# A change to a kernel

A Trainium2 kernel in raw Bass. Each change is traced through the code before it is run; then its result is given, and at the end why.

## The inputs

From the reference program:

~~~python
kernel_name = 'mk_perceiver_d1_seqx_r2_18a80c'
~~~

The reference program's inputs, by name, type and shape:

~~~text
x: float32 [4, 128, 512]
ctx_768: float32 [4, 2048, 384]
L0_xattn_Wq: float32 [512, 512]
L0_xattn_bq: float32 [512]
L0_xattn_Wk: float32 [384, 512]
L0_xattn_bk: float32 [512]
L0_xattn_Wv: float32 [384, 512]
L0_xattn_bv: float32 [512]
L0_attn_W_dq: float32 [512, 128]
L0_attn_W_uq: float32 [128, 512]
L0_attn_q_ln_g: float32 [128]
L0_attn_q_ln_b: float32 [128]
L0_attn_W_dkv: float32 [512, 128]
L0_attn_W_ukv: float32 [128, 1024]
L0_attn_kv_ln_g: float32 [128]
L0_attn_kv_ln_b: float32 [128]
L0_attn_W_o: float32 [512, 512]
L0_ffn_gate_w: float32 [16, 512]
L0_ffn_bias_e: float32 [16]
L0_ffn_up_w: float32 [16, 256, 512]
L0_ffn_down_w: float32 [16, 512, 256]
L0_ffn_shared_up: float32 [1024, 512]
L0_ffn_shared_down: float32 [512, 1024]
~~~

## The kernel

This version passes the check below. Parts that the changes do not touch are left out, as marked.

~~~python
from contextlib import ExitStack
import math
import numpy as np
import concourse.bass as bass
from concourse import mybir
P = 128
F32 = mybir.dt.float32
F32R = mybir.dt.float32r
U8 = mybir.dt.uint8
I32 = mybir.dt.int32
ALU = mybir.AluOpType
ACT = mybir.ActivationFunctionType
AX = mybir.AxisListType
SHARED_BLOCKS = 4
def layer_program(nc, x, ctx_in, ctxT_in, wqT, wkT, wv, wd, wu, woT, experts, bq, bk, bv, gate, bias_e,
                  gammas_betas, out):
    NB, S, D = x.shape
    NKEY, TD = ctx_in.shape[1:]
    DC = D // P
    TC = TD // P
    CHUNK = 512
    KT = CHUNK // P
    NCH = NKEY // CHUNK
    G = NB * NCH
# ... lines 25 to 32 left out
    HALF = DC * IC * P
    T = NB * S
# ... lines 35 to 47 left out
    NW = 5
    W_V, W_D, W_O = range(2, NW)
    TDB = TD + 2
    assert S == P and HALF == IC * D and NE == GROUPS * PER and wd.shape[2] == 2 * P
    assert NB == 4 and HT == 4 and ROWS == 4 and NCH == KT == 4 and NSH == SHARED_BLOCKS
    with ExitStack() as es:
        def sb(name, shape, dt=F32):
            return es.enter_context(nc.sbuf_tensor(name, shape, dt))
        def at(name, shape, offset, dt=F32):
            return nc.alloc_sbuf_tensor_at(name, shape, dt, offset=offset)
        def f32(ap):
            return ap.bitcast(F32)
        def sem(name):
            return es.enter_context(nc.semaphore(name))
        ident = sb("ident", [P, P])
# ... lines 63 to 65 left out
        earlier = sb("earlier", [P, NE, NE])
        ones = sb("ones", [P, 1])
# ... lines 68 to 72 left out
        bq_s = sb("bq_s", [P, DC])
        bk_s = sb("bk_s", [P, DC])
        bq2 = sb("bq2", [P, DC, 2], F32R)
        bias4 = sb("bias4", [P, TC + 1])
# ... lines 77 to 82 left out
        res = sb("res", [P, NB, D])
# ... lines 84 to 86 left out
        xT_h = sb("xT_h", [P, DC, T], F32R)
        xT_l = sb("xT_l", [P, DC, T], F32R)
        raw_at = -(-nc.sbuf_base // 32) * 32
        raw = sb("raw", [P, 2, 2 * HALF])
# ... lines 91 to 100 left out
        wT = sb("wT", [P, 2, CHUNK])
# ... lines 102 to 117 left out
        ccol = sb("ccol", [P, NB])
# ... lines 119 to 124 left out
        RING_B, S_B, QK_B, WV_B, CT_B, W_B = ((RING + RING_T) * KT * TD * 4, 2 * NKEY * 4, 2 * TC * T * 4, 2 * TC * D * 4,
                                              4 * TC * CHUNK * 4, 4 * HALF * 4)
# ... lines 127 to 129 left out
        s_at = ring_at + RING_B
        qk_at = s_at + S_B
# ... lines 132 to 136 left out
        def wx_place(e):
            return wx_at + e * EXPERT_B
        ring = at("ring", [P, RING, KT, TD], ring_at)
        ring_T = at("ring_T", [P, RING_T, TC, CHUNK], ring_at + RING * KT * TD * 4)
# ... lines 141 to 146 stand in the diff
        cT = at("cT", [P, 2, 2, TC, CHUNK], ct_at, F32R)
        wo_w = at("wo_w", [P, 2, DC * D], ct_at + 2 * HALF * 4, F32R)
        UW = at("UW", [P, 4 * HALF], uw_at, F32R)
        DW = at("DW", [P, 4 * HALF], dw_at, F32R)
        wq_h, wq_l = UW[:, 0:2 * HALF], UW[:, 2 * HALF:4 * HALF]
        wk2 = at("wk2", [P, 2, DC, TDB], dw_at, F32R)
# ... lines 153 to 156 left out
        onorm = at("onorm", [P, TD], uw_at + 4 * 3 * HALF)
        cqn = at("cqn", [P, 2 * P], uw_at + 4 * (3 * HALF + TD))
        oT_h, oT_l = DW[:, 2 * HALF:2 * HALF + TD], DW[:, 2 * HALF + TD:2 * HALF + 2 * TD]
        aT_first = DW[:, 2 * HALF + 2 * TD:3 * HALF + 2 * TD].rearrange("p (i t) -> p i t", i=2)
# ... lines 161 to 210 left out
        after = [qk_at + QK_B]
# ... lines 212 to 240 left out
        x_rows = nc.dram_tensor("x_rows", (T, D), F32, kind="Internal").ap()
        y_rows = nc.dram_tensor("y_rows", (T * TOP_K + NG * P, D), F32, kind="Internal").ap()
        bank = [es.enter_context(nc.psum_tensor(f"bank{i}", [P, 512], F32)) for i in range(8)]
        x_in, small_in = [sem(f"x_in{b}") for b in range(NB)], sem("small_in")
        raw_in = [sem("raw_in0"), sem("raw_in1")]
        ctx_at = [sem(f"ctx_in{i}") for i in range(RING)]
        ctxT_at = [sem(f"ctxT_in{i}") for i in range(RING_T)]
        consts, numbers = sem("consts"), sem("numbers")
# ... lines 249 to 254 stand in the diff
        u_hi, u_lo, d_hi, d_lo = sem("u_hi"), sem("u_lo"), sem("d_hi"), sem("d_lo")
        var_ok, rstd_ok, xn_ok, xT_mm, xhi_ok, xlo_ok = (sem(n) for n in ("var_ok", "rstd_ok", "xn_ok", "xT_mm", "xhi_ok", "xlo_ok"))
        small_ok, wu_in = sem("small_ok"), sem("wu_in")
        bv_ok = sem("bv_ok")
        qk_mm, qkhi_ok, qklo_ok, c_mm, c_ok = (sem(n) for n in ("qk_mm", "qkhi_ok", "qklo_ok", "c_mm", "c_ok"))
        cThi_ok, cTlo_ok, s_mm, s_ok, xnb_ok, w_ok, wT_mm, wT_ok, o_mm, o_ok = (sem(n) for n in (
            "cThi_ok", "cTlo_ok", "s_mm", "s_ok", "xnb_ok", "w_ok", "wT_mm", "wT_ok", "o_mm", "o_ok"))
        oT_mm, oThi_ok, oTlo_ok, att_mm, down_mm, var2_ok, rstd2_ok, cqn_ok, cqT_mm, cf_ok = (sem(n) for n in (
            "oT_mm", "oThi_ok", "oTlo_ok", "att_mm", "down_mm", "var2_ok", "rstd2_ok", "cqn_ok", "cqT_mm", "cf_ok"))
        qkv_mm, qkv_ok, hs_mm, hnb_ok, exp_ok, hrd_ok, hw_ok, hwT_mm, hwT_ok, a_mm, ahi_ok, alo_ok, wo_mm, x2_ok = (sem(n) for n in (
            "qkv_mm", "qkv_ok", "hs_mm", "hnb_ok", "exp_ok", "hrd_ok", "hw_ok", "hwT_mm", "hwT_ok", "a_mm", "ahi_ok", "alo_ok", "wo_mm", "x2_ok"))
        lg_mm, rexp_ok, sel_ok, cnt_mm, cnt_ok, ent_ok, ent_mm, idx_ok = (sem(n) for n in (
            "lg_mm", "rexp_ok", "sel_ok", "cnt_mm", "cnt_ok", "ent_ok", "ent_mm", "idx_ok"))
        up_mm, relu_ok, sq_ok, g_ok, acc_mm, base_ok, y_out = (sem(n) for n in (
            "up_mm", "relu_ok", "sq_ok", "g_ok", "acc_mm", "base_ok", "y_out"))
        y_ok = [sem(f"y_ok{b}") for b in range(NB)]
        rows_out = [sem(f"rows_out{b}") for b in range(NB)]
        xs_in = [sem(f"xs_in{i}") for i in range(NXS)]
        wx_in = [sem(f"wx_in{g}") for g in range(GS)]
        ys_out = [sem(f"ys_out{i}") for i in range(NYS)]
        yr_in = [sem(f"yr_in{k}") for k in range(TOP_K)]
        xsT_mm, xsT_ok, hs_up, hs_ok, hsT_mm, hsT_ok, ys_mm, ys_ok = (sem(n) for n in (
            "xsT_mm", "xsT_ok", "hs_up", "hs_ok", "hsT_mm", "hsT_ok", "ys_mm", "ys_ok"))
        up_copied, down_copied, up_third, down_third = sem("up_copied"), sem("down_copied"), sem("up_third"), sem("down_third")
        u_lo_pool, d3_in = sem("u_lo_pool"), sem("d3_in")
        zeros_out, token_ok, ylo_ok, end_mm = (sem(n) for n in ("zeros_out", "token_ok", "ylo_ok", "end_mm"))
        dve_link, pool_link = sem("dve_link"), sem("pool_link")
        IN_SLOT = (2, 1)
        NSMALL = 5
        def tok(b):
            return slice(b * S, (b + 1) * S)
        LAG = 5
        POST = NCH - 1 + LAG + 1
        U_STEP = POST + 4
        UNITS = NB * ROWS
        WO_STEP = U_STEP + ROWS - 1 + 3
        STEPS = WO_STEP + NCH * (NB - 1) + 3
        B_S, B_W, B_O, B_POST, B_A = 2, 3, 4, 5, 7
        B_ACC, B_UP = (1, B_O, B_A, B_S), ((B_POST, 0), (6, B_W))
        def rows_bank(b):
            return 1 if b < NB // 2 else B_S
        FIRST = 2
        HT_TOK = T // 2
        UP_SPLIT, DOWN_SPLIT = (25, 26), (28, 30)
        UP_STEP = ((26, 27), (28, 28))
        DOWN_STEP = ((30, 31), (31, 32))
        B_XT, B_H, B_HT, B_Y = (0, B_POST), (6, B_W), (1, B_O), (B_A, B_S)
        def half_bank(e, h):
# ... lines 303 to 310 stand in the diff
            b, r = divmod(step - first, NCH)
            return b if r == 0 and 0 <= b < NB else None
        def unit_at(step, lag):
            u = step - U_STEP - lag
            return u if 0 <= u < UNITS else None
        order = sorted([(POST + 1 + NCH * b, "middle", b) for b in range(NB)] +
                       [(WO_STEP + 1 + NCH * b, "last", b) for b in range(NB)])
        norm_no = {(kind, b): NB + i for i, (_, kind, b) in enumerate(order)}
# ... lines 319 to 322 left out
        def last_user(g, q):
            n = copy_no(g, q) - NC
            return GS + n // (NQ - 1) if n >= 0 else None
# ... lines 326 to 338 stand in the diff
                    sp.wait_ge(o_mm, g - RING + 1)
                src = ctx_in[b, c * CHUNK:(c + 1) * CHUNK, :].rearrange("(p k) t -> p k t", k=KT)
                sp.dma_start(ring[:, g % RING], src).then_inc(ctx_at[g % RING], 16)
            def load_chunk_T(g):
                if g >= RING_T:
                    sp.wait_ge(cTlo_ok, TC * (g - RING_T + 1))
                sp.dma_start(ring_T[:, g % RING_T], ctxT_in[g].rearrange("p (t n) -> p t n", t=TC)).then_inc(ctxT_at[g % RING_T], 16)
            def load_item(n, src, cols):
                sp.dma_start(raw[:, n % 2, 0:cols], src.rearrange("p c n -> p (c n)")).then_inc(raw_in[n % 2], 16)
# ... lines 348 to 355 left out
            load_item(W_V, wv, TC * D)
# ... lines 357 to 370 left out
            def load_expert(e):
                n = 2 * HALF if e < NSH - 1 else HALF
                sp.dma_start(raw[:, e % 2, 0:n], experts[e, :, 0:n]).then_inc(raw_in[e % 2], 16)
# ... lines 374 to 379 left out
            sp.wait_ge(o_mm, G)
# ... lines 381 to 413 left out
            for b in range(NB):
                sp.wait_ge(y_ok[b], 1)
                sp.dma_start(out[b], res[:, b, :]).then_inc(y_out, 16)
            sp.wait_ge(y_out, 16 * NB)
        @block.gpsimd
        def _(pool):
            nc.gpsimd.memset(ident[:], 0.0).then_inc(pool_link, 1)
# ... lines 421 to 424 left out
            nc.gpsimd.memset(ones[:], 1.0)
            pool.wait_ge(pool_link, 3)
            nc.gpsimd.affine_select(out=ident[:], in_=ident[:], compare_op=ALU.not_equal, fill=1.0, base=0,
# ... lines 428 to 435 left out
            numbers_of(own_row, [[SLOT, NE]])
            numbers_of(filled, [[SLOT, MORE]], SLOT)
            numbers_of(place_no, [[1, TOP_K]]).then_inc(numbers, 1)
# ... lines 439 to 449 stand in the diff
                if (b := batch_at(step, POST + 2)) is not None:
                    pool.wait_ge(var2_ok, b + 1)
                    nc.gpsimd.tensor_tensor(rstd2[:, b, :], var2[:, b, :], mhalf[:, 0:2], ALU.pow).then_inc(rstd2_ok, 1)
                if (u := unit_at(step, 1)) is not None:
# ... lines 454 to 456 left out
                    rd = hrd[:, b, r * HT:(r + 1) * HT].unsqueeze(2).to_broadcast([P, HT, P])
                    nc.gpsimd.tensor_tensor(w3, w3, rd, ALU.mult).then_inc(hw_ok, 1)
                if (b := batch_at(step, WO_STEP)) is not None:
                    n = norm_no["last", b]
                    inverse_root(n)
                    pool.wait_ge(xn_ok, n + 1)
                    nc.gpsimd.dma_start(x_rows[tok(b), :], xn[:, n % 2, :]).then_inc(rows_out[b], 16)
            pool.wait_ge(o_mm, G)
            numbers_of(token_no, [[1, T]])
# ... lines 466 to 470 left out
            nc.gpsimd.tensor_tensor(u_part(NSH - 1, 1), raw[:, 1, 0:HALF], f32(u_part(NSH - 1, 0)), ALU.subtract).then_inc(u_lo_pool, 1)
# ... lines 472 to 507 left out
        def _(act_e):
            copy = nc.scalar.copy
            def item_hi(n, dst, cols):
                act_e.wait_ge(raw_in[n % 2], 16 * (n // 2))
                copy(dst, raw[:, n % 2, 0:cols]).then_inc(w_hi, 1)
            def up_hi(e):
                act_e.wait_ge(raw_in[e % 2], (e // 2 + IN_SLOT[e % 2] + 1) * 16)
                copy(u_part(e, 0), raw[:, e % 2, 0:HALF]).then_inc(u_hi, 1)
            def down_hi(e):
                copy(d_part(e, 0), raw[:, e % 2, HALF:2 * HALF]).then_inc(d_hi, 1)
            def rows_hi(n, b, src):
                act_e.wait_ge(xT_mm, n + 1)
                copy(xT_h[:, :, tok(b)], src[:, :].rearrange("p (c t) -> p c t", c=DC)).then_inc(xhi_ok, 1)
            def chunk_hi(g, t):
                if t == 0:
                    act_e.wait_ge(ctxT_at[g % RING_T], 16 * (g // RING_T + 1))
                if g >= 2 and t == 0:
                    act_e.wait_ge(s_mm, g - 1)
                copy(cT[:, g % 2, 0, t, :], ring_T[:, g % RING_T, t, :]).then_inc(cThi_ok, 1)
# ... lines 527 to 538 left out
            def squares_half(e, h):
                k = FIRST * h + e + 1
                a = act[:, e, :, half(h)]
                act_e.wait_ge(up_mm, k)
                nc.scalar.activation(a, bank[half_bank(e, h)][:].rearrange("p (m t) -> p m t", m=IC), ACT.Relu).then_inc(relu_ok, 1)
                act_e.wait_ge(relu_ok, k)
                nc.scalar.activation(gh[:, e, :, half(h)], a, ACT.Square)
                nc.scalar.activation(a, a, ACT.Square).then_inc(sq_ok, 1)
            def query_key_hi(h):
# ... lines 548 to 569 stand in the diff
                w = sc[:, b % 2, c * CHUNK:(c + 1) * CHUNK]
                nc.scalar.activation(w, w, ACT.Exp, bias=xnb[:, b:b + 1], scale=XSCALE,
                                     accum_out=xden[:, NCH * b + c:NCH * b + c + 1]).then_inc(w_ok, 1)
            for step in range(1, STEPS):
                if (b := batch_at(step, WO_STEP)) is not None:
                    act_e.wait_ge(a_mm, b + 1)
                    copy(aT(b, 0), bank[B_A][:]).then_inc(ahi_ok, 1)
                    if b == NB - 1:
                        for e in range(FIRST, NSH):
# ... lines 579 to 585 stand in the diff
                        chunk_hi(step, 2)
                g = step - LAG
                if 0 <= g < G:
                    act_e.wait_ge(wT_mm, g + 1)
                    if g >= 2:
                        act_e.wait_ge(o_mm, g - 1)
                    copy(wT[:, g % 2, :], bank[B_W][:]).then_inc(wT_ok, 1)
                if (b := batch_at(step, POST)) is not None:
                    act_e.wait_ge(oT_mm, b + 1)
                    copy(oT_h, bank[B_POST][:, 0:TD]).then_inc(oThi_ok, 1)
                if U_STEP <= step < G:
                    chunk_hi(step, 2)
                for c in range(1, NCH):
                    if (b := batch_at(step, NCH + c)) is not None:
                        chunk_weights(b, c)
# ... lines 601 to 606 stand in the diff
                    if u >= ROWS:
                        act_e.wait_ge(a_mm, u // ROWS)
                    copy(hwT(u), bank[B_W][:]).then_inc(hwT_ok, 1)
                if (b := batch_at(step, POST + 3)) is not None:
                    for i in (1, 0):
                        act_e.wait_ge(qkv_mm, 3 * b + 2 - i)
                        nc.scalar.activation(qk_s[:, i, :], bank[(B_S, B_POST)[i]][:], ACT.Identity,
                                             scale=(HSCALE, 1.0)[i]).then_inc(qkv_ok, 1)
                if (b := batch_at(step, WO_STEP + 1)) is not None:
                    rows_hi(norm_no["last", b], b, bank[rows_bank(b)])
                if step == G + 1:
                    act_e.wait_ge(s_mm, G)
# ... lines 619 to 639 left out
                if (b := batch_at(step, POST + 2)) is not None:
                    act_e.wait_ge(cqT_mm, b + 1)
                    act_e.wait_ge(qkv_mm, 3 * b)
                    for i in range(2):
                        last = nc.scalar.activation(cf[:, i, :], bank[B_POST][:, i * P:(i + 1) * P], ACT.Identity,
                                                    bias=gb_s[:, i, 1:2], scale=gb_s[:, i, 0:1])
                    last.then_inc(cf_ok, 1)
                if (b := batch_at(step, POST + 3)) is not None:
                    act_e.wait_ge(qkv_mm, 3 * b + 3)
                    copy(v_s[:, b % 2, :], bank[B_S][:]).then_inc(qkv_ok, 1)
# ... lines 650 to 678 left out
            def copy_up(g, expert):
# ... lines 680 to 686 left out
                copy(up_copy[place(g, q)][:], WX[:, bass.ds(expert * (2 * HALF), HALF)]).then_inc(up_third, 1)
            def copy_down(g, expert):
# ... lines 689 to 693 left out
                copy(down_copy[place(g, q)][:], WX[:, bass.ds(expert * (2 * HALF) + HALF, HALF)]).then_inc(down_third, 1)
# ... lines 695 to 709 left out
        def _(dve):
            V_ = nc.vector
            links = [0]
            def link(ins):
                links[0] += 1
                ins.then_inc(dve_link, 1)
                dve.wait_ge(dve_link, links[0])
            def item_lo(n, hi, lo, cols):
                dve.wait_ge(w_hi, n - W_V + 1)
                V_.tensor_tensor(lo, raw[:, n % 2, 0:cols], f32(hi), ALU.subtract).then_inc(w_lo, 1)
            def up_lo(e):
                dve.wait_ge(u_hi, e + 1)
                V_.tensor_tensor(u_part(e, 1), raw[:, e % 2, 0:HALF], f32(u_part(e, 0)), ALU.subtract).then_inc(u_lo, 1)
            def down_lo(e):
                dve.wait_ge(d_hi, e + 1)
                V_.tensor_tensor(d_part(e, 1), raw[:, e % 2, HALF:2 * HALF], f32(d_part(e, 0)), ALU.subtract).then_inc(d_lo, 1)
            def moments(n, b):
                link(V_.bn_stats(stats[:, n, :], res[:, b, :]))
                link(V_.bn_aggr(mv[:, n, :], stats[:, n, :]))
                V_.tensor_scalar(var[:, n:n + 1], mv[:, n, 1:2], EPS, None, ALU.add).then_inc(var_ok, 1)
            def normalise(n, b):
                if n >= 2:
                    dve.wait_ge(xT_mm, n - 1)
                    kind, before = order[n - 2 - NB][1:] if n - 2 >= NB else ("first", 0)
                    if kind == "last":
                        dve.wait_ge(rows_out[before], 16)
                dve.wait_ge(rstd_ok, n + 1)
                V_.tensor_scalar(xn[:, n % 2, :], res[:, b, :], mv[:, n, 0:1], rstd[:, n:n + 1],
                                 ALU.subtract, ALU.mult).then_inc(xn_ok, 1)
            def rows_lo(n, b, src):
                dve.wait_ge(xhi_ok, n + 1)
                V_.tensor_tensor(xT_l[:, :, tok(b)], src[:, :].rearrange("p (c t) -> p c t", c=DC),
                                 f32(xT_h[:, :, tok(b)]), ALU.subtract).then_inc(xlo_ok, 1)
# ... lines 743 to 756 left out
            def gated(e):
                for m in range(IC):
                    dve.wait_ge(sq_ok, IC * e + m + 1)
                    V_.tensor_tensor(inner(gl, gl2, e, m), act[:, e % 2, m, :], f32(inner(gh, gh2, e, m)), ALU.subtract).then_inc(g_ok, 1)
            def gated_half(e, h):
                dve.wait_ge(sq_ok, FIRST * h + e + 1)
                V_.tensor_tensor(gl[:, e, :, half(h)], act[:, e, :, half(h)], f32(gh[:, e, :, half(h)]), ALU.subtract).then_inc(g_ok, 1)
# ... lines 764 to 812 left out
            def rows_of_groups():
# ... lines 814 to 828 left out
                V_.tensor_tensor(r_pos[:], r_pos[:], own, ALU.add).then_inc(cnt_ok, 1)
# ... lines 830 to 848 left out
            def group_entries():
                dve.wait_ge(ent_mm, 1)
                V_.tensor_copy(s_cw[:], bank[B_POST][:, NG:2 * NG])
                link(V_.tensor_copy(s_ent[:], bank[B_POST][:, 0:NG]))
                V_.tensor_scalar(s_int[:], s_ent[:], 1.0, 0.0, ALU.subtract, ALU.max)
                link(V_.scalar_tensor_tensor(out=s_free[:], in0=s_ent[:], scalar=0.0, in1=spare_row[:], op0=ALU.is_equal, op1=ALU.mult))
                V_.tensor_scalar(s_token[:], s_ent[:, NG - NL:NG], 0.0, -float(T), ALU.is_equal, ALU.mult)
                V_.tensor_scalar(from_row[:], s_int[:], 2, None, ALU.logical_shift_right)
                V_.scalar_tensor_tensor(out=to_row[:], in0=s_ent[:], scalar=1.0, in1=s_free[:],
                                        op0=ALU.subtract, op1=ALU.add).then_inc(idx_ok, 1)
                dve.wait_ge(idx_ok, 1)
                link(V_.tensor_copy(s_row[:], from_row[:, NG - NL:NG]))
                link(V_.tensor_tensor(s_token[:], s_token[:], s_row[:], ALU.add))
            def query_lo(h):
                dve.wait_ge(wq_hi, h + 1)
                V_.tensor_tensor(wq_l[:, h * D:(h + 1) * D], raw[:, 0, h * D:(h + 1) * D], f32(wq_h[:, h * D:(h + 1) * D]),
                                 ALU.subtract).then_inc(wq_lo_ok, 1)
# ... lines 866 to 872 stand in the diff
            link(V_.tensor_copy(wk2[:, 0, :, TD:TDB], keys))
# ... lines 874 to 894 stand in the diff
                                 ALU.subtract).then_inc(cTlo_ok, 1)
            for t in range(TC):
                chunk_lo(0, t)
# ... lines 898 to 907 stand in the diff
                V_.tensor_tensor(gate_l[:], gate_s[:], f32(gate_h[:]), ALU.subtract).then_inc(small_ok, 1)
# ... lines 909 to 916 stand in the diff
                    dve.wait_ge(ahi_ok, b + 1)
                    V_.tensor_tensor(aT(b, 1), bank[B_A][:], f32(aT(b, 0)), ALU.subtract).then_inc(alo_ok, 1)
# ... lines 919 to 925 stand in the diff
                        chunk_lo(step, 2)
                if (b := batch_at(step, POST + 1)) is not None:
                    dve.wait_ge(att_mm, b + 1)
                    dve.wait_ge(bv_ok, 1)
                    link(V_.tensor_tensor(res[:, b, :], bank[B_POST][:], res[:, b, :], ALU.add))
                    moments(norm_no["middle", b], b)
                if (b := batch_at(step, WO_STEP + 1)) is not None:
                    normalise(norm_no["last", b], b)
                if (b := batch_at(step, POST)) is not None:
                    dve.wait_ge(oThi_ok, b + 1)
                    V_.tensor_tensor(oT_l, bank[B_POST][:, 0:TD], f32(oT_h), ALU.subtract).then_inc(oTlo_ok, 1)
                if (u := unit_at(step, 1)) is not None and step <= G + 1:
                    inverse_sums(u)
                b = batch_at(step, POST + 1)
                within = b is not None and G < step and unit_at(step, 0) is not None
                if (u := unit_at(step, 0)) is not None:
                    if within:
                        mask_and_max(u, lambda: normalise(norm_no["middle", b], b))
                    else:
                        mask_and_max(u)
                if (u := unit_at(step, 1)) is not None and step > G + 1 and u < UNITS - 1:
                    inverse_sums(u)
# ... lines 948 to 954 stand in the diff
                g = step - 1
                if 0 <= g < G:
                    b, c = divmod(g, NCH)
                    dve.wait_ge(s_mm, g + 1)
                    if b >= 2:
                        dve.wait_ge(wT_mm, NCH * (b - 2) + c + 1)
                    V_.tensor_scalar(sc[:, b % 2, c * CHUNK:(c + 1) * CHUNK], bank[s_bank(g)][:], ccol[:, b:b + 1], None,
                                     ALU.add, ALU.max, accum_out=xmax[:, g:g + 1]).then_inc(s_ok, 1)
                    if c == NCH - 1:
                        dve.wait_ge(s_ok, g + 1)
                        link(V_.reduce_max(xm[:, b:b + 1], xmax[:, NCH * b:NCH * (b + 1)], AX.X))
# ... lines 966 to 972 stand in the diff
                if (b := batch_at(step, POST + 2)) is not None:
                    dve.wait_ge(down_mm, b + 1)
                    for i in range(2):
                        last = V_.bn_stats(stats2[:, b, i, :], bank[B_POST][:, i * P:(i + 1) * P])
# ... lines 977 to 980 left out
                    V_.tensor_scalar(var2[:, b, :], mv2[:, b, :, 1], EPS, None, ALU.add).then_inc(var2_ok, 1)
                    dve.wait_ge(rstd2_ok, b + 1)
                    for i in range(2):
                        last = V_.tensor_scalar(cqn[:, i * P:(i + 1) * P], bank[B_POST][:, i * P:(i + 1) * P],
                                                mv2[:, b, i, 0:1], rstd2[:, b, i:i + 1], ALU.subtract, ALU.mult)
                    last.then_inc(cqn_ok, 1)
                if (b := batch_at(step, POST + 1)) is not None:
                    rows_lo(norm_no["middle", b], b, bank[B_POST])
                if (b := batch_at(step, POST - 1)) is not None:
# ... lines 990 to 993 left out
                    if b >= 1:
                        dve.wait_ge(oT_mm, b)
                    V_.tensor_scalar(onorm[:], bank[B_O][:, 0:TD], xrd[:, b:b + 1], None, ALU.mult).then_inc(o_ok, 1)
                if (b := batch_at(step, WO_STEP)) is not None:
                    dve.wait_ge(wo_mm, b + 1)
                    V_.tensor_tensor(res[:, b, :], bank[B_S][:], res[:, b, :], ALU.add).then_inc(x2_ok, 1)
# ... lines 1000 to 1025 left out
            def middle_of(g):
                d = NQ * (g - GS) + 1
                _, values = nc.values_load_multi_w_load_instructions(
# ... lines 1029 to 1047 left out
            for b in range(NB):
                V_.tensor_tensor(res[:, b, :], bank[B_ACC[b]][:], res[:, b, :], ALU.add).then_inc(base_ok, 1)
# ... lines 1050 to 1053 left out
            def results_lo(g):
# ... lines 1055 to 1060 left out
                V_.scalar_tensor_tensor(out=ys_l[i][:], in0=bank[B_Y[g % 2]][:], scalar=s_cw[:, g:g + 1],
                                        in1=f32(ys_h[:, g % NYS, :]), op0=ALU.mult, op1=ALU.subtract).then_inc(ylo_ok, 1)
# ... lines 1063 to 1082 left out
            def add_last(b):
                dve.wait_ge(end_mm, b + 1)
                V_.tensor_tensor(res[:, b, :], res[:, b, :], bank[B_END[b]][:], ALU.add).then_inc(y_ok[b], 1)
# ... lines 1086 to 1095 left out
        def _(pe):
            mm = nc.tensor.matmul
            def split_mm(dst, a, b, start, stop):
                mm(dst, a[0], b[1], start=start, stop=False)
                mm(dst, a[0], b[0], start=False, stop=False)
                return mm(dst, a[1], b[0], start=False, stop=stop)
            def rows_T(n, dst):
                pe.wait_ge(xn_ok, n + 1)
# ... lines 1104 to 1109 stand in the diff
                pe.wait_ge(wk_lo_ok, h + 1)
                if h == 0:
                    pe.wait_ge(bk_ok, 1)
                for d in range(DC):
                    o = h * D + d * P
                    last = split_mm(bank[d][:, 0:TDB], (wq_h[:, o:o + P], wq_l[:, o:o + P]), (wk2[:, 0, h, :], wk2[:, 1, h, :]),
# ... lines 1116 to 1150 stand in the diff
                if e == NSH - 1:
                    pe.wait_ge(u_lo_pool, 1)
                for m in range(IC):
                    for c in range(DC):
                        o = c * IC * P + m * P
                        last = split_mm(bank[B_UP[e % 2][m]][:], (u_part(e, 0)[:, o:o + P], u_part(e, 1)[:, o:o + P]),
                                        (xT_h[:, c, :], xT_l[:, c, :]), c == 0, c == DC - 1)
# ... lines 1158 to 1160 left out
            def down_tile(e, b, first=False, final=False):
                for m in range(IC):
                    o = m * D
                    last = split_mm(bank[B_ACC[b]][:], (inner(gh, gh2, e, m)[:, tok(b)], inner(gl, gl2, e, m)[:, tok(b)]),
# ... lines 1165 to 1183 left out
            def first_experts(step):
                for e in range(FIRST):
                    for m in range(IC):
                        if step == UP_STEP[e][m]:
                            pe.wait_ge(xlo_ok, norm_no["last", 1] + 1)
                            if e == 0:
                                pe.wait_ge(qkv_ok, 3 * NB - 1)
# ... lines 1191 to 1200 left out
            def pair_scores(u):
                b, r = divmod(u, ROWS)
                pe.wait_ge(qkv_ok, 3 * b + 2)
                if u >= 2:
                    pe.wait_ge(exp_ok, u)
                for j in range(HT):
                    for i in range(2):
                        rows = slice((r + i) * DH, (r + i + 1) * DH)
                        o = slice(j * P, (j + 1) * P)
                        last = mm(bank[hs_bank(u + i)][:, o], qk_s[rows, 0, o], qk_s[rows, 1, o], start=True, stop=True)
                last.then_inc(hs_mm, 2)
            def unit_T(u, step):
                pe.wait_ge(hw_ok, u + 1)
                if step - LAG < G:
                    pe.wait_ge(wT_ok, step - LAG + 1)
                elif u >= 1:
                    pe.wait_ge(hwT_ok, u)
# ... lines 1218 to 1226 stand in the diff
                    pe.wait_ge(w_ok, g + 1)
                    if (u := unit_at(step, 3)) is not None:
                        pe.wait_ge(hwT_ok, u + 1)
                    elif g >= 1:
                        pe.wait_ge(wT_ok, g)
                    for k in range(KT):
# ... lines 1233 to 1245 stand in the diff
                    pe.wait_ge(cTlo_ok, TC * (g + 1))
                    if g == 0:
# ... lines 1248 to 1253 stand in the diff
                        last = split_mm(bank[s_bank(g)][:], (qk_h[:, t, tok(b)], qk_l[:, t, tok(b)]),
                                        (cT[:, g % 2, 0, t, :], cT[:, g % 2, 1, t, :]), t == 0, t == TC - 1)
# ... lines 1256 to 1261 stand in the diff
                    pe.wait_ge(w_lo, LO_D)
                    pe.wait_ge(xlo_ok, norm_no["middle", b] + 1)
                    for c in range(DC):
                        o = c * 2 * P
                        last = split_mm(bank[B_POST][:, 0:2 * P], (xT_h[:, c, tok(b)], xT_l[:, c, tok(b)]),
                                        (wd_h[:, o:o + 2 * P], wd_l[:, o:o + 2 * P]), c == 0, c == DC - 1)
                    last.then_inc(down_mm, 1)
                if (b := batch_at(step, POST + 3)) is not None:
                    pe.wait_ge(cf_ok, b + 1)
                    pe.wait_ge(wu_in, 16)
                    for i in (1, 0):
                        if i == 0 and step <= G:
# ... lines 1274 to 1276 left out
                        for j in range(HT):
                            last = mm(bank[(B_S, B_POST)[i]][:, j * P:(j + 1) * P], wu_s[:, i * D + j * P:i * D + (j + 1) * P],
# ... lines 1279 to 1286 left out
                if (b := batch_at(step, WO_STEP)) is not None:
                    pe.wait_ge(w_lo, LO_O)
                    pe.wait_ge(alo_ok, b + 1)
                    if b < NB - 1:
                        pe.wait_ge(qkv_ok, 3 * (b + 2))
# ... lines 1292 to 1300 left out
                if 0 <= g < G:
# ... lines 1302 to 1304 left out
                    if c == 0 and b >= 1:
                        pe.wait_ge(o_ok, b)
# ... lines 1307 to 1312 left out
                if (u := unit_at(step, 2)) is not None and u % ROWS == ROWS - 1:
                    b = u // ROWS
                    pe.wait_ge(hwT_ok, u + 1)
                    pe.wait_ge(qkv_ok, 3 * b + 3)
# ... lines 1317 to 1338 left out
                if (b := batch_at(step, POST + 3)) is not None:
                    pe.wait_ge(qkv_ok, 3 * b + 2)
                    mm(bank[B_S][:], cf[:, 1, :], wu_s[:, 2 * D:3 * D], start=True, stop=True).then_inc(qkv_mm, 1)
                if (b := batch_at(step, WO_STEP + 2)) is not None:
                    pe.wait_ge(xlo_ok, norm_no["last", b] + 1)
# ... lines 1344 to 1483 left out
def kernel(**inputs):
# ... lines 1485 to 1487 left out
    D = a["x"].shape[2]
# ... lines 1489 to 1527 left out
~~~

## The check

Each version is built for the chip and then run in the instruction-level simulator with its race detector on. The run must end, and the outputs must be finite and agree with the reference within bounds. A version can fail by a data race, a semaphore race, a deadlock, NaN or inf, wrong values, a read of memory that it has not written, or a refusal by the build. The simulator fills memory that was never written with NaN and refuses most reads of bytes that still belong to an earlier tile. The race detector takes semaphore waits and drains, with what follows from them, as order. Queue order serves between TensorE's matmuls and transposes, except in the row-tile case below; on another engine it does not order a compute instruction's write after an earlier compute instruction's read, whatever the distance. It also counts as data races, when nothing orders them, two engines on one PSUM bank and 32-partition quadrant, reads included; two matmuls from different row tiles of one tiling mode into one bank and quadrant; and two Pool instructions in which different Q7 cores both read or both write the same 16 partitions, the cores being counted from each operand's start partition. A wait on an engine's compute instruction covers its earlier compute instructions. Most reads of SBUF or PSUM bytes last written under another tensor's name are refused, padding included.

## Change 1, to the kernel above

~~~diff
--- before.py
+++ after.py
@@ -141,6 +141,7 @@
         sc = at("sc", [P, 2, NKEY], s_at)
         M2 = at("M2", [P, 2, DC, TDB], s_at, F32R)
         row_s = at("row_s", [2, TDB], s_at + 2 * DC * TDB * 4)
+        const_s = at("const_s", [2, T], s_at + 2 * DC * TDB * 4 + 1568)
         qk_h = at("qk_h", [P, TC, T], qk_at, F32R)
         qk_l = at("qk_l", [P, TC, T], qk_at + TC * T * 4, F32R)
         wv_w = at("wv_w", [P, 2, TC * D], wv_at, F32R)
@@ -249,6 +250,7 @@
         w_hi, w_lo = sem("w_hi"), sem("w_lo")
         wqk_in, bqk_in = [sem(f"wqk_in{h}") for h in range(DC)], sem("bqk_in")
         wq_hi, wk_hi, wq_lo_ok, wk_lo_ok, bk_ok = (sem(n) for n in ("wq_hi", "wk_hi", "wq_lo_ok", "wk_lo_ok", "bk_ok"))
+        warm_ok, const_ok = sem("warm_ok"), sem("const_ok")
         m_mm, mhi_ok, mlo_ok, row_mm, row_ok, bias_mm, bias_ok = (sem(n) for n in (
             "m_mm", "mhi_ok", "mlo_ok", "row_mm", "row_ok", "bias_mm", "bias_ok"))
         LO_V, LO_D, LO_O = 1, 2, 3
@@ -303,8 +305,11 @@
             return B_UP[e][0] if h else B_POST
         def half(h):
             return slice(h * HT_TOK, (h + 1) * HT_TOK)
+        HB = NB // 2 * S
+        WARM = 5
+        B_QK, B_ROW, B_X = (5, 0, 1), 4, (7, 6)
         def s_bank(g):
-            return (B_S, 1)[g % 2]
+            return B_A if g == 1 else (B_S, 1)[g % 2]
         def hs_bank(u):
             return 0 if u % 2 else 6
         def batch_at(step, first):
@@ -326,13 +331,18 @@
         block = es.enter_context(nc.Block())
         @block.sync
         def _(sp):
-            for h in range(DC):
-                sp.dma_start(res[:, h, :], x[h]).then_inc(x_in[h], 16)
+            def load_query_weights(h):
                 sp.dma_start(raw[:, 0, h * D:(h + 1) * D], wqT[:, h, :]).then_inc(wqk_in[h], 16)
-                sp.dma_start(raw[:, 1, h * TD:(h + 1) * TD], wkT[:, h, :]).then_inc(wqk_in[h], 16)
-                if h == 0:
-                    sp.dma_start(bk_s[:], bk).then_inc(bqk_in, 16)
-                    sp.dma_start(bq_s[:], bq).then_inc(bqk_in, 16)
+            def load_rows(b):
+                sp.dma_start(res[:, b, :], x[b]).then_inc(x_in[b], 16)
+            load_query_weights(0)
+            load_rows(0)
+            load_query_weights(1)
+            load_rows(1)
+            load_query_weights(2)
+            load_query_weights(3)
+            load_rows(2)
+            load_rows(3)
             def load_chunk(g):
                 b, c = divmod(g, NCH)
                 if g >= RING:
@@ -439,11 +449,18 @@
             def inverse_root(n):
                 pool.wait_ge(var_ok, n + 1)
                 nc.gpsimd.tensor_tensor(rstd[:, n:n + 1], var[:, n:n + 1], mhalf[:, 0:1], ALU.pow).then_inc(rstd_ok, 1)
-            for h in range(DC):
-                inverse_root(h)
+            def key_lo(h):
                 pool.wait_ge(wk_hi, h + 1)
                 nc.gpsimd.tensor_tensor(wk2[:, 1, h, 0:TD], raw[:, 1, h * TD:(h + 1) * TD], f32(wk2[:, 0, h, 0:TD]),
                                         ALU.subtract).then_inc(wk_lo_ok, 1)
+            key_lo(0)
+            inverse_root(0)
+            key_lo(1)
+            key_lo(2)
+            inverse_root(1)
+            key_lo(3)
+            inverse_root(2)
+            inverse_root(3)
             for step in range(1, STEPS):
                 if (b := batch_at(step, POST + 1)) is not None:
                     inverse_root(norm_no["middle", b])
@@ -548,22 +565,38 @@
                 act_e.wait_ge(wqk_in[h], 32)
                 copy(wq_h[:, h * D:(h + 1) * D], raw[:, 0, h * D:(h + 1) * D]).then_inc(wq_hi, 1)
                 copy(wk2[:, 0, h, 0:TD], raw[:, 1, h * TD:(h + 1) * TD]).then_inc(wk_hi, 1)
-            query_key_hi(0)
+            def load_key_weights(h):
+                act_e.dma_start(raw[:, 1, h * TD:(h + 1) * TD], wkT[:, h, :]).then_inc(wqk_in[h], 16)
+            load_key_weights(0)
+            act_e.dma_start(bk_s[:], bk).then_inc(bqk_in, 16)
+            act_e.dma_start(bq_s[:], bq).then_inc(bqk_in, 16)
             for h in range(1, DC):
+                load_key_weights(h)
+            for h in range(DC):
                 query_key_hi(h)
-                rows_hi(h - 1, h - 1, bank[3 + h])
-            rows_hi(NB - 1, NB - 1, bank[3 + NB])
+            for b in range(2):
+                rows_hi(b, b, bank[B_X[b]])
             for d in range(DC):
                 act_e.wait_ge(m_mm, d + 1)
                 copy(M2[:, 0, d, :], bank[d][:, 0:TDB]).then_inc(mhi_ok, 1)
+            for b in range(2, NB):
+                rows_hi(b, b, bank[B_X[b % 2]])
+            act_e.wait_ge(row_mm, 1)
+            copy(row_s[:], bank[B_ROW][0:2, 0:TDB]).then_inc(row_ok, 1)
             for t in range(TC):
                 chunk_hi(0, t)
-            act_e.wait_ge(row_mm, 1)
-            copy(row_s[:], bank[7][0:2, 0:TDB]).then_inc(row_ok, 1)
             act_e.wait_ge(bias_ok, 1)
+            def queries_hi(half):
+                for t in range(TC):
+                    act_e.wait_ge(qk_mm, half * TC + t + 1)
+                    nc.scalar.activation(qk_h[:, t, half * HB:(half + 1) * HB], bank[B_QK[t]][:, half * HB:(half + 1) * HB],
+                                         ACT.Identity, bias=bias4[:, t:t + 1]).then_inc(qkhi_ok, 1)
+            queries_hi(0)
             for t in range(TC):
-                act_e.wait_ge(qk_mm, t + 1)
-                nc.scalar.activation(qk_h[:, t, :], bank[4 + t][:], ACT.Identity, bias=bias4[:, t:t + 1]).then_inc(qkhi_ok, 1)
+                chunk_hi(1, t)
+            queries_hi(1)
+            act_e.wait_ge(row_mm, 2)
+            copy(const_s[:], bank[B_ROW][0:2, :]).then_inc(const_ok, 1)
             act_e.wait_ge(small_in, 16 * NSMALL)
             def chunk_weights(b, c):
                 act_e.wait_ge(xnb_ok, b + 1)
@@ -579,7 +612,7 @@
                             up_hi(e)
                             if e < NSH - 1:
                                 down_hi(e)
-                if step < G:
+                if 1 < step < G:
                     chunk_hi(step, 0)
                     chunk_hi(step, 1)
                     if step < U_STEP:
@@ -601,6 +634,7 @@
                 if step == 1:
                     item_hi(W_V, wv_w[:, 0, :], TC * D)
                 if step == 2:
+                    act_e.wait_ge(row_mm, 1)
                     item_hi(W_D, wd_h, HALF)
                 if (u := unit_at(step, 2)) is not None:
                     act_e.wait_ge(hwT_mm, u + 1)
@@ -866,7 +900,7 @@
             def first_moments(b):
                 dve.wait_ge(x_in[b], 16)
                 moments(b, b)
-            first_moments(0)
+            V_.memset(wT[:, 0, :], 0.0).then_inc(warm_ok, 1)
             dve.wait_ge(bqk_in, 32)
             keys = bk_s[:].unsqueeze(2).to_broadcast([P, DC, 2])
             V_.tensor_copy(bq2[:, :, 0], bq_s[:])
@@ -874,21 +908,24 @@
             V_.tensor_tensor(bq2[:, :, 1], bq_s[:], f32(bq2[:, :, 0]), ALU.subtract)
             V_.tensor_tensor(wk2[:, 1, :, TD:TDB], keys, f32(wk2[:, 0, :, TD:TDB]), ALU.subtract).then_inc(bk_ok, 1)
             query_lo(0)
+            first_moments(0)
+            query_lo(1)
+            normalise(0, 0)
             first_moments(1)
-            normalise(0, 0)
-            query_lo(1)
+            query_lo(2)
+            query_lo(3)
+            normalise(1, 1)
             first_moments(2)
-            normalise(1, 1)
-            query_lo(2)
             first_moments(3)
             normalise(2, 2)
-            query_lo(3)
             normalise(3, 3)
-            for b in range(NB):
-                rows_lo(b, b, bank[4 + b])
+            for b in range(2):
+                rows_lo(b, b, bank[B_X[b]])
             for d in range(DC):
                 dve.wait_ge(mhi_ok, d + 1)
                 V_.tensor_tensor(M2[:, 1, d, :], bank[d][:, 0:TDB], f32(M2[:, 0, d, :]), ALU.subtract).then_inc(mlo_ok, 1)
+            for b in range(2, NB):
+                rows_lo(b, b, bank[B_X[b % 2]])
             def chunk_lo(g, t):
                 dve.wait_ge(cThi_ok, TC * g + t + 1)
                 V_.tensor_tensor(cT[:, g % 2, 1, t, :], ring_T[:, g % RING_T, t, :], f32(cT[:, g % 2, 0, t, :]),
@@ -898,10 +935,16 @@
             dve.wait_ge(bias_mm, 1)
             V_.tensor_copy(bias4[:], bank[3][:, 2 * NB:2 * NB + TC + 1]).then_inc(bias_ok, 1)
             dve.wait_ge(bias_ok, 1)
+            def queries_lo(half):
+                o = slice(half * HB, (half + 1) * HB)
+                for t in range(TC):
+                    dve.wait_ge(qkhi_ok, half * TC + t + 1)
+                    V_.scalar_tensor_tensor(out=qk_l[:, t, o], in0=bank[B_QK[t]][:, o], scalar=bias4[:, t:t + 1],
+                                            in1=f32(qk_h[:, t, o]), op0=ALU.add, op1=ALU.subtract).then_inc(qklo_ok, 1)
+            queries_lo(0)
             for t in range(TC):
-                dve.wait_ge(qkhi_ok, t + 1)
-                V_.scalar_tensor_tensor(out=qk_l[:, t, :], in0=bank[4 + t][:], scalar=bias4[:, t:t + 1],
-                                        in1=f32(qk_h[:, t, :]), op0=ALU.add, op1=ALU.subtract).then_inc(qklo_ok, 1)
+                chunk_lo(1, t)
+            queries_lo(1)
             def small_parts():
                 dve.wait_ge(small_in, 16 * NSMALL)
                 link(V_.tensor_copy(gate_h[:], gate_s[:]))
@@ -909,8 +952,7 @@
                 V_.tensor_tensor(res[:], res[:], bv_s[:].unsqueeze(1).to_broadcast([P, NB, D]), ALU.add).then_inc(bv_ok, 1)
             def query_constants():
                 dve.wait_ge(c_mm, 1)
-                link(V_.tensor_reduce(out=ccol[:], in_=bank[3][:, 0:2 * NB].rearrange("p (b i) -> p b i", b=NB), op=ALU.add, axis=AX.X))
-                V_.tensor_scalar(ccol[:], ccol[:], bias4[:, TC:TC + 1], None, ALU.add).then_inc(c_ok, 1)
+                V_.tensor_scalar(ccol[:], bank[3][:, 0:NB], bias4[:, TC:TC + 1], None, ALU.add).then_inc(c_ok, 1)
                 dve.wait_ge(c_ok, 1)
             for step in range(1, STEPS):
                 if (b := batch_at(step, WO_STEP)) is not None:
@@ -919,7 +961,7 @@
                     if b == NB - 1:
                         up_lo(FIRST)
                         down_lo(FIRST)
-                if step < G:
+                if 1 < step < G:
                     chunk_lo(step, 0)
                     chunk_lo(step, 1)
                     if step < U_STEP:
@@ -948,7 +990,6 @@
                 if (b := batch_at(step, POST + 1)) is not None and not within:
                     normalise(norm_no["middle", b], b)
                 if step == 1:
-                    item_lo(W_V, wv_w[:, 0, :], wv_w[:, 1, :], TC * D)
                     query_constants()
                 if step == POST - 2:
                     small_parts()
@@ -966,7 +1007,9 @@
                         V_.tensor_scalar(xnb[:, b:b + 1], xm[:, b:b + 1], -XSCALE, None, ALU.mult).then_inc(xnb_ok, 1)
                 if U_STEP <= step < G:
                     chunk_lo(step, 2)
-                if step == 2:
+                if step == LAG:
+                    item_lo(W_V, wv_w[:, 0, :], wv_w[:, 1, :], TC * D)
+                if step == LAG + 1:
                     item_lo(W_D, wd_h, wd_l, HALF)
                 if (b := batch_at(step, WO_STEP + 1)) is not None:
                     rows_lo(norm_no["last", b], b, bank[rows_bank(b)])
@@ -1104,6 +1147,9 @@
                 for c in range(DC):
                     last = nc.tensor.transpose(dst[:, c * P:(c + 1) * P], xn[:, n % 2, c * P:(c + 1) * P], ident[:])
                 last.then_inc(xT_mm, 1)
+            pe.wait_ge(warm_ok, 1)
+            for _ in range(WARM):
+                mm(bank[B_QK[0]][:, 0:2 * P], wT[:, 0, 0:P], wT[:, 0, 0:2 * P], start=True, stop=True)
             pe.wait_ge(consts, 5)
             def queries_to_keys(h):
                 pe.wait_ge(wq_lo_ok, h + 1)
@@ -1116,35 +1162,46 @@
                                     h == 0, h == DC - 1)
                     if h == DC - 1:
                         last.then_inc(m_mm, 1)
-            for h in range(DC - 1):
-                queries_to_keys(h)
-                rows_T(h, bank[4 + h])
-            rows_T(NB - 1, bank[3 + NB])
-            queries_to_keys(DC - 1)
-            pe.wait_ge(xlo_ok, NB)
+            queries_to_keys(0)
+            queries_to_keys(1)
+            rows_T(0, bank[B_X[0]])
+            queries_to_keys(2)
+            rows_T(1, bank[B_X[1]])
+            queries_to_keys(3)
+            for b in range(2, NB):
+                pe.wait_ge(xlo_ok, b - 1)
+                rows_T(b, bank[B_X[b % 2]])
             for h in range(DC):
                 for i in range(2):
-                    last = mm(bank[7][0:2, 0:TDB], bq2[:, h, :], wk2[:, i, h, :], start=h == 0 and i == 0, stop=h == DC - 1 and i == 1)
+                    last = mm(bank[B_ROW][0:2, 0:TDB], bq2[:, h, :], wk2[:, i, h, :], start=h == 0 and i == 0, stop=h == DC - 1 and i == 1)
             last.then_inc(row_mm, 1)
+            def bias_columns():
+                pe.wait_ge(row_ok, 1)
+                for t in range(TC):
+                    mm(bank[3][:, 2 * NB + t:2 * NB + t + 1], row_s[:, t * P:(t + 1) * P], ones[0:2, 0:1], start=True, stop=True)
+                mm(bank[3][:, 2 * NB + TC:2 * NB + TC + 1], row_s[:, TD:TD + 1].to_broadcast([2, P]), ones[0:2, 0:1],
+                   start=True, stop=True).then_inc(bias_mm, 1)
+            for part in range(2):
+                pe.wait_ge(xlo_ok, 2 * part + 2)
+                o = slice(part * HB, (part + 1) * HB)
+                for c in range(DC):
+                    for t in range(TC):
+                        if part == 0:
+                            pe.wait_ge(mlo_ok, min(c + 1 + (c == 0 and t == 2), DC))
+                        last = split_mm(bank[B_QK[t]][:, o], (M2[:, 0, c, t * P:(t + 1) * P], M2[:, 1, c, t * P:(t + 1) * P]),
+                                        (xT_h[:, c, o], xT_l[:, c, o]), c == 0, c == DC - 1)
+                        if c == DC - 1:
+                            last.then_inc(qk_mm, 1)
+                if part == 0:
+                    bias_columns()
             for c in range(DC):
-                pe.wait_ge(mlo_ok, c + 1)
-                for t in range(TC):
-                    last = split_mm(bank[4 + t][:], (M2[:, 0, c, t * P:(t + 1) * P], M2[:, 1, c, t * P:(t + 1) * P]),
-                                    (xT_h[:, c, :], xT_l[:, c, :]), c == 0, c == DC - 1)
-                    if c == DC - 1:
-                        last.then_inc(qk_mm, 1)
-                if c == 0:
-                    pe.wait_ge(row_ok, 1)
-                    pe.wait_ge(mlo_ok, DC)
-                    for t in range(TC):
-                        mm(bank[3][:, 2 * NB + t:2 * NB + t + 1], row_s[:, t * P:(t + 1) * P], ones[0:2, 0:1], start=True, stop=True)
-                    mm(bank[3][:, 2 * NB + TC:2 * NB + TC + 1], row_s[:, TD:TD + 1].to_broadcast([2, P]), ones[0:2, 0:1],
-                       start=True, stop=True).then_inc(bias_mm, 1)
+                mm(bank[B_ROW][0:2, :], M2[:, :, c, TD], xT_h[:, c, :], start=c == 0, stop=False)
+                last = mm(bank[B_ROW][0:2, :], M2[:, :, c, TD], xT_l[:, c, :], start=False, stop=c == DC - 1)
+            last.then_inc(row_mm, 1)
             def query_constants():
+                pe.wait_ge(const_ok, 1)
                 for b in range(NB):
-                    for c in range(DC):
-                        mm(bank[3][:, 2 * b:2 * b + 2], xT_h[:, c, tok(b)], M2[:, :, c, TD], start=c == 0, stop=False)
-                        last = mm(bank[3][:, 2 * b:2 * b + 2], xT_l[:, c, tok(b)], M2[:, :, c, TD], start=False, stop=c == DC - 1)
+                    last = mm(bank[3][:, b:b + 1], const_s[:, tok(b)], ones[0:2, 0:1], start=True, stop=True)
                 last.then_inc(c_mm, 1)
             def up(e, between=None):
                 pe.wait_ge(u_lo, min(e + 1, NSH - 1))
@@ -1218,9 +1275,7 @@
                 for j in range(HT):
                     last = nc.tensor.transpose(bank[B_W][:, j * P:(j + 1) * P], hw[:, u % 2, j * P:(j + 1) * P], ident[:])
                 last.then_inc(hwT_mm, 1)
-            for step in range(1, STEPS):
-                if (u := unit_at(step, 0)) is not None and u % 2 == 0:
-                    pair_scores(u)
+            def chunk_T(step):
                 g = step - LAG
                 if 0 <= g < G:
                     b, c = divmod(g, NCH)
@@ -1233,13 +1288,7 @@
                         o = c * CHUNK + k * P
                         last = nc.tensor.transpose(bank[B_W][:, k * P:(k + 1) * P], sc[:, b % 2, o:o + P], ident[:])
                     last.then_inc(wT_mm, 1)
-                if (b := batch_at(step, POST)) is not None:
-                    pe.wait_ge(o_ok, b + 1)
-                    if b >= 1:
-                        pe.wait_ge(qkv_ok, 3 * b - 1)
-                    for t in range(TC):
-                        last = nc.tensor.transpose(bank[B_POST][:, t * P:(t + 1) * P], onorm[:, t * P:(t + 1) * P], ident[:])
-                    last.then_inc(oT_mm, 1)
+            def chunk_scores(step):
                 g = step - 1
                 if 0 <= g < G:
                     b = g // NCH
@@ -1248,6 +1297,8 @@
                         pe.wait_ge(qklo_ok, TC)
                     elif g >= 2:
                         pe.wait_ge(s_ok, g - 1)
+                    if g == 3:
+                        pe.wait_ge(qklo_ok, 2 * TC)
                     if (v := batch_at(step, POST + 4)) is not None:
                         pe.wait_ge(qkv_ok, 3 * v + 3)
                     for t in range(TC):
@@ -1256,6 +1307,21 @@
                     last.then_inc(s_mm, 1)
                     if g == 0:
                         query_constants()
+            for step in range(1, STEPS):
+                if (u := unit_at(step, 0)) is not None and u % 2 == 0:
+                    pair_scores(u)
+                if step != LAG:
+                    chunk_T(step)
+                if (b := batch_at(step, POST)) is not None:
+                    pe.wait_ge(o_ok, b + 1)
+                    if b >= 1:
+                        pe.wait_ge(qkv_ok, 3 * b - 1)
+                    for t in range(TC):
+                        last = nc.tensor.transpose(bank[B_POST][:, t * P:(t + 1) * P], onorm[:, t * P:(t + 1) * P], ident[:])
+                    last.then_inc(oT_mm, 1)
+                chunk_scores(step)
+                if step == LAG:
+                    chunk_T(step)
                 if (u := unit_at(step, 2)) is not None and not G < step < G + LAG:
                     unit_T(u, step)
                 if (b := batch_at(step, POST + 2)) is not None:
~~~

### Trace

**1. The hunks in order.**
- `const_s` [2,T] is placed inside the S region, at `s_at + 2*DC*TDB*4 + 1568`.
- Semaphores `warm_ok` and `const_ok` are new.
- `HB`, `WARM`, `B_QK=(5,0,1)`, `B_ROW=4` and `B_X=(7,6)` are new; `s_bank(1)` becomes 7.
- SP loads only wq and x; wk, bk and bq move to the ACT queue.
- Pool: `key_lo` and `inverse_root` are reordered.
- ACT: rows_hi order, row_s from bank 4, queries in two halves, `chunk_hi(1,·)` hoisted, `const_s` copied.
- ACT: a `row_mm` wait at step 2.
- DVE: wT memset, new moments/normalise order, rows_lo split around M2, queries in halves, `ccol` from `bank[3][:, 0:NB]`, `item_lo` moved to steps 5 and 6.
- PE: warm matmuls, new row order, queries in two parts, constants as a row in bank 4, `chunk_T` and `chunk_scores` split, with their order swapped at step LAG.

**2. Sizes and const_s.** `B_QK` with `bank[B_QK[t]]` gives TC=3, so TD=384 and TDB=386. DC=4, T=512 and NKEY=2048. M2 takes 2·4·386·4 = 12352 bytes. `row_s` takes 1544 of the 1568 bytes set aside. `const_s` takes 2048 and ends at 15968, under S_B = 16384. It overlaps sc[1], bytes 13920 to 15968, which are chunks c=2 and 3 of b=1. DVE writes those at g=6 and 7 after `s_mm` 7. PE reads `const_s` in `query_constants`, which it issues before the scores of g=1, so the wait covers it. The bytes are written under that name by `copy(const_s[:], ...)`, and PE waits `const_ok`. The placement holds.

**3. Loads.** `wqk_in[h]` receives 16 from SP and 16 from ACT. The only wait printed is 32, the full total, so neither DMA alone can meet it. The Trainium skill's warning about intermediate counts is respected. `bqk_in` gets 32 and is awaited at 32. ACT issues all its DMAs before its first wait, so the move blocks nothing. The raw reuse guards stand in lines left out.

**4. Early order: can it lock?**
- DVE `normalise(0)` needs `rstd_ok` 1. Pool gives it after `key_lo(0)`, which needs `wk_hi` 1; ACT gives that without other waits.
- `normalise(1)` needs root 1, which comes after `key_lo(2)`, needing `wk_hi` 3. ACT runs all four `query_key_hi` before `rows_hi`, so it arrives.
- `normalise(2)` waits `xT_mm` 1. PE has issued `rows_T(0)` after weights 0 and 1, whose `query_lo` come earlier on DVE.
- `normalise(3)` waits `xT_mm` 2. `rows_T(1)` follows `queries_to_keys(2)`, fed by `query_lo(2)`, which is also earlier.
- `rows_T(2)` waits `xlo_ok` 1 and `rows_T(3)` waits 2. DVE reaches `rows_lo(0)` and `rows_lo(1)` before the M2 parts.

No cycle appears here.

**5. Warm matmuls.** `V_.memset(wT[:, 0, :], 0.0)` fills all 512 columns; the matmuls read 0:128 and 0:256 after `warm_ok` 1. They write bank 5 columns 0:256, which PE itself later overwrites with start=True. ACT's later write of wT waits `wT_mm`, a later PE instruction. Those operands are written and ordered.

**6. Banks 7, 6 and 0 to 3 before the queries.** ACT reads bank 7 for rows 0, then DVE reads it after `xhi_ok` 1 while ACT is on bank 6. PE rewrites 7 after `xlo_ok` 1, and 6 after `xlo_ok` 2. M2: ACT reads bank d after `m_mm` d+1, DVE after `mhi_ok` d+1. Query part 0 takes bank 0 at (c=0, t=1) after `mlo_ok` 1, and bank 1 at (c=0, t=2) after `min(0+1+1, 4)` = 2. Both banks are already read out. `row_s` comes from bank 4 after `row_mm` 1, and the second row group rewrites bank 4 after `row_ok` 1. All ordered.

**7. Do the two query parts collide in a bank?** HB = 256.
- Part 0 writes columns 0:256 of banks 5, 0 and 1; at c=3 it raises `qk_mm` to 1, 2 and 3. Then PE runs `bias_columns()`, which waits only `row_ok` and raises `bias_mm`.
- Part 1 begins with `pe.wait_ge(xlo_ok, 2 * part + 2)`, i.e. 4. The `mlo_ok` wait is under `if part == 0`. No other wait stands before its first `split_mm(bank[B_QK[t]][:, o], ...)`: t=0, bank 5, columns 256:512, partitions 0 to 127.
- ACT passes `bias_ok` 1, waits `qk_mm` 1 and runs `queries_hi(0)`, reading `bank[B_QK[t]][:, 0:256]`, bank 5 at t=0.
- DVE waits `qkhi_ok` 1 and reads the same bank columns in `queries_lo(0)`.

So while ACT and DVE read bank 5 (then 0, then 1) for half 0, PE may write the same banks at other columns.

**8. Is there any indirect order?** `xlo_ok` 4 comes from DVE `rows_lo(3)`, which precedes `chunk_lo(0,·)`, the bias copy and `queries_lo(0)` on that queue, so it says nothing about them. `row_ok` comes from ACT before `queries_hi(0)`. `qklo_ok` is first awaited by PE in `chunk_scores` at g=0, after part 1. In the other direction, ACT's half 0 waits `qk_mm` 1 to 3, not 4 to 6. Neither side is held. The timing makes overlap likely too: ACT starts as soon as `bias_mm` reaches it through DVE, which is just when PE starts part 1, provided `xlo_ok` is already 4.

Different columns do not help. The Trainium skill's PSUM page says that a different address in one bank and quadrant still collides, that the hardware neither arbitrates nor stalls, and that colliding readers mostly get wrong data. The check counts it as a data race, reads included.

**9. The rest, briefly.** Part 1's start=True clears bits of the whole bank, but part 0's groups are finished by then, so no sum is lost. Scores: g=0 uses bank 2 after `qklo_ok` 3; g=1 uses bank 7, whose rows were read out by `xlo_ok` 4; g=3 uses bank 1 after `qklo_ok` 6. Tokens of b=0 and 1 lie in half 0. `bank[3]` columns 0:4 are rewritten after `const_ok`, which follows ACT's `bias_ok` wait, so DVE's bias read is done. `ccol` is one PSUM input plus a pointer scalar; legal. `chunk_T` at step 5 writes bank 3 after `w_ok` 1, which follows the `ccol` read on DVE.

**10. item_lo later.** `w_lo` 1 now comes at DVE step 5. Whether an SP load of the third item waits on it ahead of chunks 2 to 5 lies in left-out lines 357 to 370; it stays open.

**11. Weighing.** The one fault found on printed lines is the unordered sharing of banks 5, 0 and 1 between PE's part 1 and the ACT and DVE reads of half 0. No semaphore orders it on any schedule, and it lies ahead of the main loop. The SP stall is only possible and would come later. The forecast is a data race reported on a PSUM bank.

Verdict before the run: it fails with a data race (chance of passing: 4 in 100).

### Result

The version failed with a data race.

~~~text
PsumBankConflict: PSUM bank conflict (core 0): Activation READ(bank5) and the earlier PE WRITE(bank5) both use PSUM bank 5, partitions 0-31, and nothing orders them: the earlier instruction is PE instruction #138 and engine Activation is only synchronized with PE instructions through #117.
Prior Instruction I-3450 :  PE Matmult out=[dt.float32@bank5_set+256:[[512, 128], [1, 256]]] in=[dt.float32r@xT_h_set+1280:[[2048, 128], [1, 256]], dt.float32r@M2_54_set+2316:[[3088, 128], [1, 128]]] start_tensor_calc=False stop_tensor_calc=False tile_size=(128, 128) tile_position=(0, 0) 
Current Instruction I-601 : ACT Activation wait:S[qk_mm]>=1 out=[dt.float32r@qk_h_57_set:[[1536, 128], [1, 256]]] in=[dt.float32@bank5_set:[[512, 128], [1, 256]], dt.float32@bias4_set:[[4, 128], [1, 1]], 1, 0] func=ActivationFunctionType.Identity  update:S[qkhi_ok]++1
~~~

## Trying a fix

Steps 7 and 8 found this fault: the PE write to `bank5_set+256` reads `xT_h_set+1280`, which is part 1, c=2, t=0. #117 is the last bias matmul and #138 lies 21 matmuls later. Part 1 needs `qklo_ok` t+1 before it enters each bank.

~~~diff
--- before.py
+++ after.py
@@ -1189,4 +1189,6 @@
                         if part == 0:
                             pe.wait_ge(mlo_ok, min(c + 1 + (c == 0 and t == 2), DC))
+                        elif c == 0:
+                            pe.wait_ge(qklo_ok, t + 1)
                         last = split_mm(bank[B_QK[t]][:, o], (M2[:, 0, c, t * P:(t + 1) * P], M2[:, 1, c, t * P:(t + 1) * P]),
                                         (xT_h[:, c, o], xT_l[:, c, o]), c == 0, c == DC - 1)
~~~

`qklo_ok` t+1 follows DVE's read of bank `B_QK[t]`, and that follows ACT's through `qkhi_ok`, so both half 0 reads end before part 1 writes there. Those reads need only part 0, the bias columns already issued and chunk 0, so no cycle forms on printed lines. The counts stay as they were. What remains is the left-out SP code: a wait on the later `w_lo`, or a hidden overlap in memory, could still fail the run. Chance of passing: 85 in 100.

The patched version passed the check.

The pass confirms that `qklo_ok` t+1 supplies the missing order in the simulator, and that no deadlock or other fault showed behind it; the patched version was not run on a chip. The patch cures the fault. It gives up the overlap of part 1 with the reads of half 0 in the same bank, while the two halves stay. Moving part 1 to banks already read out, with `s_bank` fitted to them, would be another place to mend.

## Why change 1 failed

The check's rule decides it, and the Trainium skill's PSUM page gives the same one: two engines may not be in one bank and quadrant at once, different columns included. In the earlier kernel `qk_mm` rose only with the last query matmul into each bank, so the reads that waited for it had no later query matmul beside them in their bank.

A chip could be harmed too, where the accesses overlap in time: the page measured `PSUM_COLLISION` and wrong data in colliding reads.

The trace in hindsight. The forecast was right. Step 7 decided it by finding that part 1 waits only on `xlo_ok` 4, and step 8 ruled out indirect order. Step 10 rested on left-out lines and stayed open; the patched version keeps the later `item_lo` and passes, so no deadlock arises from it there in the simulator. Step 3 left the guards on `raw` to unseen lines, and that pass reports nothing against them. The DVE side of the same conflict, named in step 7, was not reported, but the patch's wait on `qklo_ok` orders it as well.

To carry over. When a matmul pass is cut into column halves so that readers of the first half can start early, check that the second half goes to other PSUM banks or waits for those readers; disjoint columns of one bank and quadrant still collide.
